# A change to a kernel

A Trainium2 kernel in raw Bass. Each change is traced through the code before it is run; then its result is given, and at the end why.

## The inputs

From the reference program:

~~~python
kernel_name = 'mk_seq_preln_d1_jaxref_r4_ec02d0'
~~~

The reference program's inputs, by name, type and shape:

~~~text
L0_attn_x: float32 [8, 1024, 256]
L0_attn_w_qkv: float32 [768, 256]
L0_attn_w_out: float32 [256, 256]
L0_attn_b_out: float32 [256]
L0_ffn_norm1_w: float32 [256]
L0_ffn_norm2_w: float32 [256]
L0_ffn_Wq: float32 [256, 256]
L0_ffn_Wdkv: float32 [128, 256]
L0_ffn_Wuk: float32 [256, 128]
L0_ffn_Wuv: float32 [256, 128]
L0_ffn_Wo: float32 [256, 256]
L0_ffn_ln_g: float32 [128]
L0_ffn_ln_b: float32 [128]
L0_ffn_gate_w: float32 [4, 256]
L0_ffn_gate_b: float32 [4]
L0_ffn_W1: float32 [4, 1024, 256]
L0_ffn_b1: float32 [4, 1024]
L0_ffn_W2: float32 [4, 256, 1024]
L0_ffn_b2: float32 [4, 256]
~~~

## The kernel

This version passes the check below. Parts that the changes do not touch are left out, as marked.

~~~python
from contextlib import ExitStack
import concourse.bass as bass
from concourse import mybir
P = 128
D = 256
HEADS, HD = 16, 16
LAT = 128
EXPERTS, HID = 4, 1024
B, T = 8, 1024
TT = T // P
DC = D // P
HC = HID // P
HALF = 512
GROUP = 4
GROUPS = HEADS // GROUP
VC = P // GROUP
PARTS = 3
TERMS = [(0, 0), (1, 0), (2, 0), (0, 1), (1, 1), (0, 2)]
STACK = len(TERMS) * HD
SCALE = 1.0 / 4.0
MASKED = -1e30
SLOTS = 3
UNROLL = 17
TILES = -(-(B * TT + EXPERTS - 1) // UNROLL) * UNROLL
GATHERED = 4
F32 = mybir.dt.float32
I32 = mybir.dt.int32
U32 = mybir.dt.uint32
BF16 = mybir.dt.bfloat16
ALU = mybir.AluOpType
ACT = mybir.ActivationFunctionType
AX_X = mybir.AxisListType.X
ROOT_GUESS = 0x5F3759DF
STEPS = []
for _h in range(2):
    for _kb in range(4 * _h + 4):
        _lo = max(_kb * P, _h * HALF)
        STEPS.append((_h, _kb, _lo, (_h + 1) * HALF - _lo))
NSTEP = len(STEPS)
NALL = GROUPS * NSTEP
SCORE_SLOTS = [1 if w <= HALF // 2 else 2 for _, _, _, w in STEPS]
UNITS = [("q", 0), ("k", 0), ("q", 1), ("k", 1)]
def closes(s):
    i = s % NSTEP
    return i == NSTEP - 1 or STEPS[i + 1][0] != STEPS[i][0]
def project_first(q):
    items = [(0, ("getx", q)), (0, ("table", 0, q)), (9, ("stat", 0, 0, q)), (10, ("stat", 0, 1, q)), (10, ("root", 0, q)),
             (11, ("norm", 0, 0, q)), (12, ("norm", 0, 1, q)), (13, ("turn", "xt0", 0, q)),
             (14, ("turn", "xt0", 1, q))]
    for u in range(len(UNITS)):
        at = (20, 23, 33, 39)[u]
        items += [(at, ("proj", 0, u, q)), (at + 1, ("split", 0, u, 0, 0, q)), (at + 1, ("swap", 0, u, q)),
                  (at + 1, ("sine", 0, u, q)), (at + 2, ("split", 0, u, 0, 1, q)), (at + 2, ("cosine", 0, u, q)),
                  (at + 2, ("split", 0, u, 1, 0, q)), (at + 3, ("parts", 0, u, 0, q)), (at + 3, ("split", 0, u, 1, 1, q)),
                  (at + 4, ("parts", 0, u, 1, q))]
    items += [(36, ("v", 0, 0, q)), (37, ("v", 0, 1, q))]
    return sorted(items, key=lambda x: x[0])
def project_second(q):
    items = [(0, ("turn", "yt0", 0, q)), (1, ("turn", "yt0", 1, q)), (1, ("table", 1, q)),
             (13, ("residual", q)), (16, ("op", 0, 0, q)), (18, ("op", 0, 1, q)),
             (19, ("stat", 1, 0, q)), (20, ("stat", 1, 1, q)), (20, ("root", 1, q)),
             (21, ("root", 4, q)), (21, ("norm", 1, 0, q)), (22, ("norm", 1, 1, q)),
             (23, ("turn", "xt1", 0, q)), (24, ("turn", "xt1", 1, q)), (25, ("lat", q)), (26, ("stat", 3, 0, q)),
             (26, ("stat", 3, 1, q)), (27, ("root", 3, q)), (28, ("norm", 3, 1, q)),
             (29, ("turn", "lt", 0, q)), (44, ("v", 1, 0, q)), (46, ("v", 1, 1, q))]
    for at, u in ((26, 0), (30, 1), (33, 2), (36, 3)):
        items += [(at, ("proj", 1, u, q)), (at + 1, ("swap", 1, u, q)), (at + 1, ("sine", 1, u, q)),
                  (at + 2, ("cosine", 1, u, q)), (at + 2, ("split", 1, u, 1, 0, q)), (at + 3, ("split", 1, u, 1, 1, q)),
                  (at + 4, ("parts", 1, u, 1, q))]
    return sorted(items, key=lambda x: x[0])
def finish(q):
    return [(2, ("turn", "yt1", 0, q)), (3, ("turn", "yt1", 1, q)), (3, ("op", 1, 0, q)), (5, ("op", 1, 1, q)),
            (5, ("stat", 2, 0, q)), (6, ("stat", 2, 1, q)), (6, ("root", 2, q)),
            (7, ("norm", 2, 0, q)), (7, ("norm", 2, 1, q)), (8, ("sum", q)), (8, ("turn", "xt2", 0, q)),
            (9, ("turn", "xt2", 1, q)), (10, ("gate", q)), (11, ("pick", q)), (12, ("rows", q))]
LARGE = ()
def spread(own, others):
    items, done = [], 0
    for n, item in enumerate(own):
        upto = (n + 1) * len(others) // len(own)
        now = others[done:upto]
        if now and now[0][0] in LARGE:
            items.append(("begin", now[0]))
        items += [item] + now
        done = upto
    return items
def attention(a, q, beside):
    items = []
    beside = list(beside)
    for s in range(NALL):
        g, i = divmod(s, NSTEP)
        half = STEPS[i][0]
        own = [("num", a, s, k, q) for k in range(SCORE_SLOTS[i])]
        late = own[1:] if a == 0 and i < NSTEP - 1 else []
        own = own[:len(own) - len(late)]
        if a == 0:
            per = 16 // (4 * half + 4)
            at = per * (i - 4 * half)
            dens = [("den", a, g, n % GROUP, 4 * half + n // GROUP, q) for n in range(at, at + per)]
            early = per if i == NSTEP - 1 else per // 2
            own += dens[:early]
        if s >= 1:
            own.append(("pv", a, s - 1, q))
        if s >= 2 and closes(s - 2):
            own.append(("ot", a, (s - 2) // NSTEP, STEPS[(s - 2) % NSTEP][0], q))
        own += late
        if a == 0:
            own += dens[early:]
        now = []
        while beside and beside[0][0] <= s:
            now.append(beside.pop(0)[1])
        items += spread(own, now)
    items += [("pv", a, NALL - 1, q), ("ot", a, GROUPS - 1, 1, q)]
    return items + [x for _, x in beside]
def maxima(g, q, at):
    blocks = ([(j, qb) for j in range(0, GROUP, 2) for qb in range(TT // 2)]
              + [(j, qb) for j in range(GROUP) for qb in range(TT // 2, TT)])
    return ([(at + n // 4, ("max", 1, g, j, qb, q)) for n, (j, qb) in enumerate(blocks)]
            + [(at + 5, ("mx", 1, g, q)), (at + 5, ("maxrow", g, q))])
def merged(*lists):
    return sorted((x for items in lists for x in items), key=lambda x: x[0])
def second_attention(q, others):
    beside = [(0, ("group", 1, 1, q)), (NSTEP, ("group", 1, 2, q)), (2 * NSTEP, ("group", 1, 3, q))]
    for g in range(1, GROUPS):
        beside += maxima(g, q, NSTEP * (g - 1) + 2)
    return attention(1, q, merged(beside, others))
def items_of_start():
    alone = lambda part: [x for _, x in part]
    values = [(0, ("v", 0, 0, 1)), (0, ("v", 0, 1, 1))]
    groups = [(0, ("group", 0, 1, 0)), (NSTEP, ("group", 0, 2, 0)), (2 * NSTEP, ("group", 0, 3, 0))]
    return (alone(project_first(0)) + [("group", 0, 0, 0)]
            + attention(0, 0, merged(groups, [x for x in project_first(1) if x[1][0] != "v"]))
            + alone(values) + [("group", 0, 0, 1)])
def items_of_loop():
    groups = [(0, ("group", 0, 1, 1)), (NSTEP, ("group", 0, 2, 1)), (2 * NSTEP, ("group", 0, 3, 1)),
              (3 * NSTEP, ("group", 1, 0, 0))]
    return (attention(0, 1, merged(finish(-1), project_second(0), groups, maxima(0, 0, 3 * NSTEP + 3)))
            + second_attention(0, merged(project_first(2), [(3 * NSTEP, ("group", 0, 0, 2))])))
def items_of_end():
    alone = lambda part: [x for _, x in part]
    return (alone(merged(finish(-1), project_second(0))) + [("group", 1, 0, 0)] + alone(maxima(0, 0, 0))
            + second_attention(0, []) + alone(finish(0)))
class Plan:
    USE_SLOT = ("turn", "proj", "swap", "v", "num", "den", "max", "op", "lat", "gate")
    def __init__(self, items):
        self.items = items
        self.first_of = {}
        def number(test):
            return {x: n for n, x in enumerate(x for x in items if test(x))}
        self.begun = {x[1] for x in items if x[0] == "begin"}
        uses = [x[1] if x[0] == "begin" else x for x in items if x not in self.begun]
        self.slot = {x: n for n, x in enumerate(x for x in uses if x[0] in self.USE_SLOT)}
        self.bank = number(lambda x: x[0] in ("ot", "mx"))
        self.pv = number(lambda x: x[0] == "pv")
        self.half = number(lambda x: x[0] == "pv" and closes(x[2]))
        self.unit = number(lambda x: x[0] == "proj")
        self.swap = number(lambda x: x[0] == "swap")
        self.cosine = number(lambda x: x[0] == "cosine")
        self.job = number(lambda x: x[0] == "split" and x[4] == 1)
        self.root = number(lambda x: x[0] == "root")
        self.normed = number(lambda x: x[0] == "norm" and x[2] == 1)
        self.pick = number(lambda x: x[0] == "pick")
        self.mx = number(lambda x: x[0] == "mx")
        self.getx = number(lambda x: x[0] == "getx")
        self.residual = number(lambda x: x[0] == "residual")
        self.table = number(lambda x: x[0] == "table")
        self.rows = number(lambda x: x[0] == "rows")
        self.at = {x: n for n, x in enumerate(items)}
        self.stacked, self.maxed, count, mcount = {}, {}, [0, 0], [0, 0]
        for x in items:
            if x[0] == "group":
                count[x[2] % 2] += 18 if x[1] == 0 else 9
                self.stacked[x[1:]] = count[x[2] % 2]
            if x[0] == "maxrow":
                mcount[x[1] % 2] += 1
                self.maxed[x[1:]] = mcount[x[1] % 2]
        self.stack_total, self.max_total = count, mcount
    def job_of(self, a, u, rotated, q):
        return self.job.get(("split", a, u, rotated, 1, q))
    def last_before(self, kind_test, item):
        n = self.at[item]
        found = [x for x in self.items[:n] if kind_test(x)]
        return found[-1] if found else None
def build(nc, x, wqkv, wout, bout, norms, wq, wdkv, wuk, wuv, wo, lnp, gate, gate_b, w1, b1, w2, b2,
          cos, sin, perm, ident_f, ident_b, mask_b, before, starts, tile_ids, token_ids, no_token, zero_row, out):
    rows = nc.dram_tensor("rows", ((B + 1) * T + 1, 2 * D), F32, kind="Internal").ap()
    chosen = nc.dram_tensor("chosen", (B + 1, P, TT, EXPERTS), F32, kind="Internal").ap()
    build_sequences(nc, x, wqkv, wout, bout, norms, wq, wdkv, wuk, wuv, wo, lnp, gate, gate_b,
                    cos, sin, perm, ident_f, ident_b, mask_b, rows, chosen)
    build_experts(nc, rows, chosen, norms, w1, b1, w2, b2, ident_f, before, starts, tile_ids, token_ids, no_token,
                  zero_row, out)
def build_sequences(nc, x, wqkv, wout, bout, norms, wq, wdkv, wuk, wuv, wo, lnp, gate, gate_b,
                    cos, sin, perm, ident_f, ident_b, mask_b, rows, chosen):
    scratch = nc.dram_tensor("head_parts", (6, HEADS, PARTS, HD, T), BF16, kind="Internal").ap()
    max_scratch = nc.dram_tensor("max_parts", (2, PARTS, GROUP, T), BF16, kind="Internal").ap()
    with ExitStack() as ctx:
        def sb(name, shape, dt=F32):
            return ctx.enter_context(nc.sbuf_tensor(name, shape, dt))
        def sem(name):
            return ctx.enter_context(nc.semaphore(name))
        slots = [ctx.enter_context(nc.psum_tensor(f"slot{i}", [P, 2 * HALF], F32)) for i in range(SLOTS)]
        o_bank = ctx.enter_context(nc.psum_tensor("o_bank", [P, HALF], F32))
        t_bank = ctx.enter_context(nc.psum_tensor("t_bank", [P, HALF], F32))
        wqkv_sb = sb("wqkv_sb", [P, DC, 3 * D])
        wout_sb = sb("wout_sb", [P, DC, D])
        wq_sb = sb("wq_sb", [P, DC, D])
        wdkv_sb = sb("wdkv_sb", [P, DC, LAT])
        wuk_sb = sb("wuk_sb", [P, D])
        wuv_sb = sb("wuv_sb", [P, D])
        wo_sb = sb("wo_sb", [P, DC, D])
        gate_sb = sb("gate_sb", [P, DC, EXPERTS])
        bout_sb = sb("bout_sb", [P, D])
        gate_b_sb = sb("gate_b_sb", [P, EXPERTS])
        norms_sb = sb("norms_sb", [P, 2, DC])
        ln_sb = sb("ln_sb", [P, 2])
        perm_sb = sb("perm_sb", [P, 2, P])
        idf = sb("idf", [P, P])
        idb = sb("idb", [P, P], BF16)
        mask_sb = sb("mask_sb", [P, 2, P], BF16)
        table_sb = sb("table_sb", [P, 2, T])
        xs = sb("xs", [P, TT, D])
        y0 = sb("y0", [P, TT, D])
        xn = sb("xn", [P, TT, D])
        zs = sb("zs", [P, TT, D])
        xt = sb("xt", [P, DC, T])
        tmp = sb("tmp", [P, 4 * T])
        qs = [tmp[:, 0:T], tmp[:, T:2 * T]]
        y0t = tmp[:, 0:DC * T].rearrange("p (c n) -> p c n", c=DC)
        cosq = tmp[:, 2 * T:3 * T]
        rot = tmp[:, 3 * T:4 * T]
        rest = sb("rest", [P, T])
        parts = sb("parts", [P, 2, PARTS, T], BF16)
        vs = [sb(f"vs{a}", [P, TT, HEADS, HD + 1]) for a in range(2)]
        plain = sb("plain", [P, 2, 2, GROUP * T], BF16)
        turned = sb("turned", [P, 2, 2, GROUP * T], BF16)
        x_plain = plain[:, 0, 0, :].bitcast(F32).rearrange("p (t d) -> p t d", t=TT)
        prob = sb("prob", [P, 2, GROUP * HALF])
        o_sb = sb("o_sb", [P, 2, HALF])
        sums = sb("sums", [P, TT, HEADS])
        recip = sb("recip", [P, 16])
        stats = sb("stats", [P, TT, 6])
        mv = sb("mv", [P, TT, 2])
        t8 = sb("t8", [P, 6, TT])
        xn_flat = xn[:].rearrange("p t d -> p (t d)")
        latn, latt = xn_flat[:, 0:T], xn_flat[:, T:2 * T]
        maxes = sb("maxes", [P, GROUP * TT])
        mrow = sb("mrow", [GROUP * TT, 2, P])
# ... lines 248 to 252 left out
        values_padded = sem("values_padded")
        ones_written = sem("ones_written")
        slot_filled = [sem(f"slot_filled{i}") for i in range(SLOTS)]
        slot_drained = [sem(f"slot_drained{i}") for i in range(SLOTS)]
        v_step = sem("v_step")
        x_landed = sem("x_landed")
        residual_landed = sem("residual_landed")
        table_landed = sem("table_landed")
        normed = sem("normed")
        bias_added = sem("bias_added")
        cos_done = sem("cos_done")
        rot_done = sem("rot_done")
        split_done = sem("split_done")
        onehot_ready = sem("onehot_ready")
        parts_out = [sem(f"parts_out{i}") for i in range(2)]
        stack_in = [sem(f"stack_in{i}") for i in range(2)]
        pv_done = sem("pv_done")
        o_drained = sem("o_drained")
        t_filled = sem("t_filled")
        t_drained = sem("t_drained")
        max_split = sem("max_split")
        max_out = sem("max_out")
        max_in = [sem(f"max_in{i}") for i in range(2)]
        rows_out = sem("rows_out")
        in_loop = ([v_step, x_landed, residual_landed, table_landed, normed, bias_added,
                    cos_done, rot_done, split_done, onehot_ready, pv_done, o_drained, t_filled, t_drained,
                    max_split, max_out, rows_out] + slot_filled + slot_drained + parts_out + stack_in + max_in)
        consts = [(wqkv_sb, wqkv), (idf, ident_f), (idb, ident_b), (mask_sb, mask_b), (perm_sb, perm)]
        late_consts = [(wout_sb, wout), (wq_sb, wq), (wdkv_sb, wdkv), (wuk_sb, wuk), (wuv_sb, wuv), (wo_sb, wo),
                       (gate_sb, gate), (bout_sb, bout), (gate_b_sb, gate_b), (norms_sb, norms), (ln_sb, lnp)]
        with nc.Block(no_gpsimd_drain=True) as block:
            @block.sync
            def _(sp):
                for dst, src in consts:
                    sp.dma_start(dst[:], src).then_inc(s_const, 16)
                sp.wait_ge(s_const, 16 * len(consts))
            @block.vector
            def _(dve):
                for a in range(2):
                    nc.vector.memset(vs[a][:, :, :, HD:HD + 1], 1.0).then_inc(values_padded, 1)
                nc.vector.memset(o_bank[:], 0.0).then_inc(values_padded, 1)
                for tensor in (xn, zs):
                    nc.vector.memset(tensor[:], 0.0).then_inc(values_padded, 1)
                dve.wait_ge(values_padded, 5)
            @block.gpsimd
            def _(pool):
                for par in range(2):
                    nc.gpsimd.memset(turned[STACK:STACK + PARTS, par, 1, :], 1.0).then_inc(ones_written, 1)
                pool.wait_ge(ones_written, 2)
        def run(items, b, starts=False):
            plan = Plan(items)
            xin = xs if starts else x_plain
            def filled(eng, key):
                n = plan.slot[key]
                eng.wait_ge(slot_filled[n % SLOTS], n // SLOTS + 1)
                return slots[n % SLOTS]
            def wait_drained(eng, key):
                n = plan.slot[key]
                eng.wait_ge(slot_drained[n % SLOTS], n // SLOTS + 1)
            def drained(key):
                return slot_drained[plan.slot[key] % SLOTS]
            def wait_normed(eng, which, q):
                eng.wait_ge(normed, plan.normed[("norm", which, 1, q)] + 1)
            def x_of(q):
                return x[bass.ds(b + q, 1)].rearrange("b (t p) d -> p (b t) d", p=P)
            def unit_before(n):
                return next(k for k, m in plan.unit.items() if m == n - 2)
            with nc.Block(no_gpsimd_drain=True) as block:
                @block.sync
                def _(sp):
                    def load_stack(dst, row, g, side, par):
                        h0 = GROUP * g
                        at = 0
                        for term in ([[0, 1, 2], [0, 1], [0]] if side == 0 else [[0], [0], [0], [1], [1], [2]]):
                            n = len(term) * HD
                            src = scratch[row, h0:h0 + GROUP, term[0]:term[-1] + 1].rearrange("h t d n -> (t d) h n")
                            sp.dma_start(dst[at:at + n, :].rearrange("p (h n) -> p h n", h=GROUP),
                                         src).then_inc(stack_in[par], 16)
                            at += n
                    out_count = [0, 0]
                    for item in items:
                        kind, q = item[0], item[-1]
                        if kind == "getx":
                            prior = plan.last_before(lambda k: k[0] == "pv" and k[1] == 0, item)
                            if prior:
                                sp.wait_ge(pv_done, plan.pv[prior] + 1)
                            turn = plan.last_before(lambda k: k[0] == "turn" and k[1] == "xt0", item)
                            if turn:
                                filled(sp, turn)
                            sp.dma_start(xin[:, :, :], x_of(q)).then_inc(x_landed, 16)
                        elif kind == "residual":
                            if plan.last_before(lambda k: k[0] == "rows", item):
                                sp.wait_ge(rows_out, 48)
                            sp.dma_start(xs[:], x_of(q)).then_inc(residual_landed, 16)
                        elif kind == "table":
                            prior = plan.last_before(lambda k: k[0] == "cosine", item)
                            if prior:
                                sp.wait_ge(rot_done, plan.cosine[prior] + 1)
                            sp.dma_start(table_sb[:, 0, :], cos[item[1]]).then_inc(table_landed, 16)
                            sp.dma_start(table_sb[:, 1, :], sin[item[1]]).then_inc(table_landed, 16)
                        elif kind == "parts":
                            a, u, rotated = item[1:4]
                            tensor, blk = UNITS[u]
                            job = plan.job_of(a, u, rotated, q)
                            row = 4 * a + 2 * rotated * (1 - a) + (tensor == "k")
                            sp.wait_ge(split_done, job + 1)
                            for g in range(GROUPS):
                                last = plan.last_before(lambda k: k[0] == "group" and k[1:3] == (a, g), item)
                                if last and last[3] != q:
                                    sp.wait_ge(stack_in[g % 2], 16 * plan.stacked[last[1:]])
                            for t in range(PARTS):
                                sp.dma_start(scratch[row, 8 * blk:8 * blk + 8, t],
                                             parts[:, job % 2, t, :]).then_inc(parts_out[job % 2], 16)
                            out_count[job % 2] += 16 * PARTS
                        elif kind == "group":
                            if starts and item == ("group", 0, 0, 0):
                                for dst, src in late_consts:
                                    sp.dma_start(dst[:], src).then_inc(s_const, 16)
                            a, g = item[1:3]
                            par = g % 2
                            prior = plan.last_before(lambda k: k[0] == "pv" and k[2] // NSTEP % 2 == par
                                                     and k[2] % NSTEP == NSTEP - 2, item)
                            if prior:
                                sp.wait_ge(pv_done, plan.pv[prior] + 1)
                            for i in range(2):
                                if out_count[i]:
                                    sp.wait_ge(parts_out[i], out_count[i])
                            if a == 0:
                                turn = plan.last_before(lambda k: k[0] == "turn" and k[1] == "xt0", item)
                                if turn and par == 0:
                                    filled(sp, turn)
                                for side in range(2):
                                    load_stack(plain[:, par, side], side, g, side, par)
                            for side in range(2):
                                load_stack(turned[:, par, side], 2 + 2 * a + side, g, side, par)
                        elif kind == "maxrow":
                            g = item[1]
                            par = g % 2
                            n = plan.mx[("mx", 1, g, q)]
                            sp.wait_ge(max_split, n + 1)
                            for t in range(PARTS):
                                sp.dma_start(max_scratch[par, t].rearrange("j (r n) -> (j r) n", n=P),
                                             mpart[:, t, :]).then_inc(max_out, 16)
                            sp.wait_ge(max_out, 16 * PARTS * (n + 1))
                            sp.dma_start(turned[STACK:STACK + PARTS, par, 0, :].rearrange("p (h n) -> p h n", h=GROUP),
                                         max_scratch[par]).then_inc(max_in[par], 16)
                        elif kind == "rows":
                            rows_q = rows[0:(B + 1) * T].rearrange("(b t p) c -> b p t c", b=B + 1, p=P)
                            rows_q = rows_q[bass.ds(b + q + 1, 1)].rearrange("b p t c -> (b p) t c")
                            wait_normed(sp, 2, q)
                            sp.dma_start(rows_q[:, :, 0:D], xn[:]).then_inc(rows_out, 16)
                            sp.wait_ge(onehot_ready, plan.pick[("pick", q)] + 1)
                            sp.dma_start(chosen[bass.ds(b + q + 1, 1)].rearrange("b p t e -> (b p) t e"),
                                         onehot[:]).then_inc(rows_out, 16)
                            sp.dma_start(rows_q[:, :, D:2 * D], xs[:]).then_inc(rows_out, 16)
                    if starts:
                        sp.wait_ge(s_const, 16 * (len(consts) + len(late_consts)))
                    for i in range(2):
                        if out_count[i]:
                            sp.wait_ge(parts_out[i], out_count[i])
                        if plan.stack_total[i]:
                            sp.wait_ge(stack_in[i], 16 * plan.stack_total[i])
                        if plan.max_total[i]:
                            sp.wait_ge(max_in[i], 16 * plan.max_total[i])
                    if plan.rows:
                        sp.wait_ge(rows_out, 48 * len(plan.rows))
                    if plan.getx:
                        sp.wait_ge(x_landed, 16 * len(plan.getx))
                    if plan.residual:
                        sp.wait_ge(residual_landed, 16 * len(plan.residual))
                    if plan.table:
                        sp.wait_ge(table_landed, 32 * len(plan.table))
                @block.tensor
                def _(pe):
                    def take(key):
                        n = plan.slot[key]
                        if n >= SLOTS:
                            pe.wait_ge(slot_drained[n % SLOTS], n // SLOTS)
                        return slots[n % SLOTS]
                    def give(key, ins):
                        ins.then_inc(slot_filled[plan.slot[key] % SLOTS], 1)
                    def part_of(key, part, n):
                        if key not in plan.begun:
                            return range(n)
                        return range(n // 2) if part == 0 else range(n // 2, n)
                    def turn(key, part):
                        what, c, q = key[1:]
                        if what == "xt0":
                            wait_normed(pe, 0, q)
                            src = lambda t: xin[:, t, c * P:(c + 1) * P]
                        elif what == "yt0":
                            src = lambda t: y0[:, t, c * P:(c + 1) * P]
                        elif what == "lt":
                            wait_normed(pe, 3, q)
                            src = lambda t: latn[:, t * P:(t + 1) * P]
                        else:
                            if what == "xt1":
                                wait_normed(pe, 1, q)
                            elif what == "xt2":
                                wait_normed(pe, 2, q)
                            else:
                                last_ot = plan.last_before(lambda k: k[0] == "ot" and k[1] == 1, key)
                                if last_ot:
                                    pe.wait_ge(t_drained, plan.bank[last_ot] + 1)
                            src = lambda t: xn[:, t, c * P:(c + 1) * P]
                        slot = take(key)
                        for t in part_of(key, part, TT):
                            last = nc.tensor.transpose(slot[:, t * P:(t + 1) * P], src(t), idf[:])
                        if part:
                            give(key, last)
                    def project(key, part):
                        a, u, q = key[1:]
                        tensor, blk = UNITS[u]
                        if a == 1 and tensor == "k":
                            wait_drained(pe, ("turn", "lt", 0, q))
                        else:
                            for c in range(DC):
                                wait_drained(pe, ("turn", f"xt{a}", c, q))
                        slot = take(key)
                        for half in part_of(key, part, 2):
                            cols = slice(half * HALF, (half + 1) * HALF)
                            if a == 1 and tensor == "k":
                                pairs = [(wuk_sb[:, blk * P:(blk + 1) * P], latt[:, cols])]
                            elif a == 1:
                                pairs = [(wq_sb[:, c, blk * P:(blk + 1) * P], xt[:, c, cols]) for c in range(DC)]
                            else:
                                at = (tensor == "k") * D + blk * P
                                pairs = [(wqkv_sb[:, c, at:at + P], xt[:, c, cols]) for c in range(DC)]
                            for c, (w, r) in enumerate(pairs):
                                last = nc.tensor.matmul(slot[:, cols], w, r, start=c == 0, stop=c == len(pairs) - 1)
                        if part:
                            give(key, last)
                    def swap(key):
                        a, u, q = key[1:]
                        wait_drained(pe, ("proj", a, u, q))
                        slot = take(key)
                        for half in range(2):
                            cols = slice(half * HALF, (half + 1) * HALF)
                            last = nc.tensor.matmul(slot[:, cols], perm_sb[:, a, :], qs[plan.swap[key] % 2][:, cols],
                                                    start=True, stop=True)
                        give(key, last)
                    def token_rows(key, part, l, w, width):
                        slot = take(key)
                        per = 2 * HALF // width
                        first = per * key[-2] if isinstance(key[-2], int) else 0
                        for i in part_of(key, part, per):
                            n = len(w)
                            for c in range(n):
                                last = nc.tensor.matmul(slot[:, i * width:(i + 1) * width], l(c, first + i), w[c],
                                                        start=c == 0, stop=c == n - 1)
                        if part:
                            give(key, last)
                    def channels(c, t):
                        return xt[:, c, t * P:(t + 1) * P]
                    def head(buf, par, side, j, rows_):
                        return buf[0:rows_, par, side, j * T:(j + 1) * T]
                    for item in items:
# ... lines 510 to 513 left out
                        if kind == "turn":
                            turn(item, part)
                        elif kind == "proj":
                            project(item, part)
                        elif kind == "swap":
                            swap(item)
                        elif kind == "v":
                            if item[1] == 0:
# ... lines 522 to 547 left out
                        elif kind == "num":
# ... lines 549 to 564 left out
                            for k in range(heads):
# ... lines 566 to 568 left out
                                last = nc.tensor.matmul(
                                    dst, head(turned, g % 2, 1, j, rows_)[:, kb * P:(kb + 1) * P],
                                    head(turned, g % 2, 0, j, rows_)[:, lo:lo + w], start=True, stop=not diagonal)
                                if diagonal:
                                    last = nc.tensor.matmul(dst[:, 0:P], idb[:], mask_sb[:, 0, :],
                                                            start=False, stop=True)
                            give(item, last)
                        elif kind == "den":
# ... lines 577 to 582 left out
                            give(item, last)
                        elif kind == "max":
                            g, j, qb = item[2:5]
                            if j == 0 and qb == 0:
# ... lines 587 to 625 left out
                        elif kind == "mx":
                            wait_drained(pe, ("max", 1, item[2], GROUP - 1, TT - 1, q))
                            if plan.bank[item] >= 1:
                                pe.wait_ge(t_drained, plan.bank[item])
                            nc.tensor.transpose(t_bank[0:GROUP * TT, 0:P], maxes[:, :], idf[:]).then_inc(t_filled, 1)
                @block.scalar
                def _(act):
                    for item in items:
                        kind, q = item[0], item[-1]
                        if starts and kind in ("turn", "proj", "v"):
                            continue
                        if kind == "turn" and item[1] == "xt0":
                            slot = filled(act, item)
                            nc.scalar.activation(xt[:, item[2], :], slot[:], ACT.Copy).then_inc(drained(item), 1)
                        elif kind == "proj" and item[1] == 0:
                            n = plan.unit[item]
                            if n >= 2:
                                _, a2, u2, q2 = unit_before(n)
                                filled(act, ("swap", a2, u2, q2))
                                act.wait_ge(cos_done, n - 1)
                                if a2 == 0:
# ... lines 647 to 673 left out
                        elif kind == "pv" and closes(item[2]) and item[1] == 1:
                            n = plan.half[item]
                            act.wait_ge(pv_done, plan.pv[item] + 1)
                            if n >= 2:
                                last = plan.last_before(lambda k: k[0] == "ot", item)
                                before = plan.last_before(lambda k: k[0] == "ot", last) or last
                                act.wait_ge(t_filled, plan.bank[before] + 1)
                            nc.scalar.activation(o_sb[:, n % 2, :], o_bank[:], ACT.Copy).then_inc(o_drained, 1)
                @block.gpsimd
                def _(pool):
                    for item in items:
                        kind, q = item[0], item[-1]
                        if kind == "residual":
                            pool.wait_ge(residual_landed, 16 * (plan.residual[item] + 1))
                            nc.gpsimd.tensor_tensor(xs[:], xs[:], bout_sb[:].unsqueeze(1).to_broadcast([P, TT, D]),
                                                    ALU.add).then_inc(bias_added, 1)
                        elif kind == "proj":
                            n = plan.unit[item]
                            wait_drained(pool, item)
                            tables = plan.last_before(lambda k: k[0] == "table", item)
                            pool.wait_ge(table_landed, 32 * (plan.table[tables] + 1))
                            if n >= 1:
                                pool.wait_ge(rot_done, n)
                            nc.gpsimd.tensor_tensor(cosq, qs[n % 2], table_sb[:, 0, :], ALU.mult).then_inc(cos_done, 1)
                @block.vector
                def _(dve):
                    steps = [0]
                    def link(ins):
                        steps[0] += 1
                        ins.then_inc(v_step, 1)
                        dve.wait_ge(v_step, steps[0])
                    def token_stats(which, part, q):
                        if which == 0 and part == 0:
                            dve.wait_ge(x_landed, 16 * (plan.getx[("getx", q)] + 1))
                        src = {0: lambda t: xin[:, t, :], 1: lambda t: xs[:, t, :], 2: lambda t: zs[:, t, :],
                               3: lambda t: latn[:, t * P:(t + 1) * P]}[which]
                        for t in range(4 * part, 4 * part + 4):
                            ins = nc.vector.bn_stats(stats[:, t, :], src(t))
                        link(ins)
                        for t in range(4 * part, 4 * part + 4):
                            ins = nc.vector.bn_aggr(mv[:, t, :], stats[:, t, :])
                        link(ins)
# ... lines 716 to 741 left out
                    def norm(item):
# ... lines 743 to 767 left out
                        else:
                            link(ins)
                    def split(item):
                        a, u, rotated, second, q = item[1:]
                        job = plan.job_of(a, u, rotated, q)
                        n = plan.unit[("proj", a, u, q)]
                        par = job % 2
                        src = rot if rotated else qs[n % 2]
                        if not second:
                            if not rotated:
                                wait_drained(dve, ("proj", a, u, q))
                            if job >= 2:
                                dve.wait_ge(parts_out[par], 16 * PARTS * (job // 2))
                            link(nc.vector.tensor_copy(parts[:, par, 0, :], src))
                            link(nc.vector.tensor_tensor(rest[:], src, parts[:, par, 0, :], ALU.subtract))
                        else:
                            link(nc.vector.tensor_copy(parts[:, par, 1, :], rest[:]))
                            nc.vector.tensor_tensor(parts[:, par, 2, :], rest[:], parts[:, par, 1, :],
                                                    ALU.subtract).then_inc(split_done, 1)
                            dve.wait_ge(split_done, job + 1)
                    for item in items:
# ... lines 789 to 807 left out
                        elif kind == "lat":
                            slot = filled(dve, item)
                            nc.vector.tensor_copy(latn, slot[:]).then_inc(drained(item), 1)
                            wait_drained(dve, item)
                        elif kind == "proj" and (item[1] == 1 or starts):
                            n = plan.unit[item]
                            if n >= 2:
                                filled(dve, ("swap", *unit_before(n)[1:]))
                                dve.wait_ge(cos_done, n - 1)
                            slot = filled(dve, item)
                            nc.vector.tensor_copy(qs[n % 2], slot[:]).then_inc(drained(item), 1)
                        elif kind == "sine":
                            key = ("swap", *item[1:])
                            tables = plan.last_before(lambda k: k[0] == "table", item)
                            dve.wait_ge(table_landed, 32 * (plan.table[tables] + 1))
                            slot = filled(dve, key)
                            nc.vector.tensor_tensor(rot, slot[:], table_sb[:, 1, :], ALU.mult).then_inc(drained(key), 1)
                        elif kind == "cosine":
                            wait_drained(dve, ("swap", *item[1:]))
                            n = plan.cosine[item]
                            dve.wait_ge(cos_done, n + 1)
                            nc.vector.tensor_tensor(rot, rot, cosq, ALU.add).then_inc(rot_done, 1)
                            dve.wait_ge(rot_done, n + 1)
                        elif kind == "split":
                            split(item)
                        elif kind == "v" and (item[1] == 1 or starts):
                            a, h = item[1:3]
# ... lines 835 to 855 left out
                        elif kind == "pick":
# ... lines 857 to 860 left out
                            for e in range(1, EXPERTS):
                                ins = nc.vector.tensor_tensor(onehot[:, :, e], onehot[:, :, e], top[:], ALU.is_gt)
                                if e < EXPERTS - 1:
                                    link(ins)
                                    link(nc.vector.tensor_tensor(top[:], top[:], onehot[:, :, e], ALU.max))
                            ins.then_inc(onehot_ready, 1)
                            dve.wait_ge(onehot_ready, plan.pick[item] + 1)
                        elif kind == "max":
                            g, j, qb = item[2:5]
                            slot = filled(dve, item)
# ... lines 871 to 917 left out
def build_experts(nc, rows, chosen, norms, w1, b1, w2, b2, ident_f, before, starts, tile_ids, token_ids, no_token,
                  zero_row, out):
    table = nc.dram_tensor("token_of_slot", (P * TILES, 1), U32, kind="Internal").ap()
    out_rows = out.rearrange("b t d -> (b t) d")
    NT = B * TT
    with ExitStack() as ctx:
        def sb(name, shape, dt=F32):
            return ctx.enter_context(nc.sbuf_tensor(name, shape, dt))
        def sem(name):
            return ctx.enter_context(nc.semaphore(name))
        def pb(name, shape):
            return ctx.enter_context(nc.psum_tensor(name, shape, F32))
# ... lines 930 to 986 left out
        y_added = sem("y_added")
        consts = [(norms_sb, norms), (idf, ident_f), (before_sb, before), (starts_sb, starts),
                  (tile_ids_sb, tile_ids), (token_ids_sb, token_ids)]
        with nc.Block() as block:
            @block.sync
            def _(sp):
                for dst, src in consts:
                    sp.dma_start(dst[:], src).then_inc(s_const, 16)
                sp.dma_start(oh[:].rearrange("p (b t) e -> p b t e", b=B),
                             chosen[1:].rearrange("b p t e -> p b t e")).then_inc(s_const, 16)
                sp.dma_start(table.rearrange("(p t) o -> p (t o)", p=P), no_token).then_inc(table_cleared, 16)
                sp.dma_start(rows[(B + 1) * T:], zero_row).then_inc(table_cleared, 16)
                for e in range(EXPERTS):
# ... lines 1000 to 1003 left out
                sp.wait_ge(scattered, 16 * NT)
                sp.dma_start(tokens[:], table.rearrange("(p t) o -> p (t o)", p=P)).then_inc(tokens_in, 16)
                sp.wait_ge(tokens_in, 16)
            @block.tensor
            def _(pe):
                pe.wait_ge(s_const, 16 * (len(consts) + 1))
                oh_flat = oh[:].rearrange("p t e -> p (t e)")
                nc.tensor.matmul(h_ps[:, 0:NT * EXPERTS], before_sb[:, 0, :], oh_flat, start=True, stop=True)
                nc.tensor.matmul(h_ps[:, HALF:HALF + NT * EXPERTS], before_sb[:, 1, :], oh_flat,
                                 start=True, stop=True).then_inc(ranked, 1)
# ... lines 1014 to 1016 left out
                def link(ins):
                    steps[0] += 1
                    ins.then_inc(d_step, 1)
                    dve.wait_ge(d_step, steps[0])
# ... lines 1021 to 1059 left out
            def _(pool):
                pool.wait_ge(placed, 1)
                pool.wait_ge(table_cleared, 32)
                for t in range(NT):
                    pool.indirect_dma_start(table, bass.IndirectOffsetOnAxis(ap=place[:, t:t + 1], axis=0),
                                            token_ids_sb[:, t:t + 1], None).then_inc(scattered, 16)
        in_loop = ([now_ready, x_turned, x_drained, h_made, h_drained, h_turned, ht_drained, y_made, y_based, y_added])
        def over_rounds(r, i, n):
            return r * (16 * len(range(i, UNROLL, GATHERED))) + 16 * n
# ... lines 1069 to 1072 left out
                    def gather(k):
                        if k >= GATHERED:
                            pool.wait_ge(y_added, k - GATHERED + 1)
                        pool.indirect_dma_start(
                            xg[:, k % GATHERED, :], None, rows,
                            bass.IndirectOffsetOnAxis(ap=now[:, k:k + 1], axis=0)).then_inc(gathered[k % GATHERED], 16)
                    def store(k):
                        pool.wait_ge(y_added, k + 1)
                        pool.indirect_dma_start(
                            out_rows, bass.IndirectOffsetOnAxis(ap=now_out[:, k:k + 1], axis=0),
                            yo[:, k % GATHERED, :], None, bounds_check=B * T - 1,
                            oob_is_err=False).then_inc(stored[k % GATHERED], 16)
# ... lines 1085 to 1097 left out
                    def turn_x(k):
                        pe.wait_ge(gathered[k % GATHERED], over_rounds(r, k % GATHERED, k // GATHERED + 1))
                        if k >= 2:
                            pe.wait_ge(x_drained, k - 1)
                        for c in range(DC):
                            last = nc.tensor.transpose(x_ps[k % 2][:, c * P:(c + 1) * P],
                                                       xg[:, k % GATHERED, c * P:(c + 1) * P], idf[:])
                        last.then_inc(x_turned, 1)
                    def hidden(k, e):
                        pe.wait_ge(x_drained, k + 1)
                        if k >= 1:
                            pe.wait_ge(h_drained, k)
                        for half in range(2):
                            for c in range(DC):
                                w = w1_sb[:, bass.ds(e, 1), c * HID + half * HALF:c * HID + (half + 1) * HALF]
                                last = nc.tensor.matmul(h_ps[:, half * HALF:(half + 1) * HALF],
                                                        xgt[:, k % 2, c * P:(c + 1) * P],
                                                        w.rearrange("p e n -> p (e n)"), start=c == 0, stop=c == DC - 1)
                        last.then_inc(h_made, 1)
                    def turn_h(k):
                        pe.wait_ge(h_drained, k + 1)
                        if k >= 1:
                            pe.wait_ge(ht_drained, k)
                        for c in range(HC):
                            last = nc.tensor.transpose(ht_ps[:, c, :], hs[:, k % 2, c * P:(c + 1) * P], idf[:])
                        last.then_inc(h_turned, 1)
                    def outputs(k, e):
                        pe.wait_ge(ht_drained, k + 1)
                        if k >= 2:
                            pe.wait_ge(y_added, k - 1)
                        for c in range(HC):
                            w = w2_sb[:, bass.ds(e, 1), c * D:(c + 1) * D]
                            last = nc.tensor.matmul(y_ps[k % 2][:, 0:D], hst[:, k % 2, c, :],
                                                    w.rearrange("p e n -> p (e n)"), start=c == 0, stop=c == HC - 1)
                        last.then_inc(y_made, 1)
# ... lines 1133 to 1148 left out
                    def move_x(k):
                        act.wait_ge(x_turned, k + 1)
                        if k >= 2:
                            act.wait_ge(h_made, k - 1)
                        for c in range(DC):
                            ins = nc.scalar.activation(xgt[:, k % 2, c * P:(c + 1) * P], x_ps[k % 2][:, c * P:(c + 1) * P],
                                                       ACT.Copy, scale=norms_sb[:, 1, c:c + 1])
                        ins.then_inc(x_drained, 1)
# ... lines 1157 to 1191 left out
def kernel(L0_attn_x, L0_attn_w_qkv, L0_attn_w_out, L0_attn_b_out, L0_ffn_norm1_w, L0_ffn_norm2_w, L0_ffn_Wq,
# ... lines 1193 to 1198 left out
    def chunked(w):
        w = np.asarray(w)
        return np.ascontiguousarray(w.T.reshape(-1, P, w.shape[0]).transpose(1, 0, 2))
    def columns(v):
        v = np.asarray(v)
        v = v.reshape(*v.shape[:-1], -1, P)
        return np.ascontiguousarray(np.moveaxis(v, -1, 0))
    def every_partition(v):
        return np.ascontiguousarray(np.broadcast_to(np.asarray(v), (P, np.asarray(v).shape[-1])))
# ... lines 1208 to 1225 left out
    at = np.arange(P)
    keys_first = np.where(at[:, None] > at[None, :], MASKED, 0.0)
    mask = np.stack([keys_first, keys_first.T], 1)
    before = np.stack([at[:, None] < at[None, :], np.ones((P, P), bool)], 1).astype(f32)
    NT = B * TT
    token_ids = (T + at[:, None] + P * np.arange(NT)[None, :]).astype(np.uint32)
    W1, W2 = np.asarray(L0_ffn_W1), np.asarray(L0_ffn_W2)
    arrays = {
# ... lines 1234 to 1243 left out
        "b2": np.broadcast_to(np.asarray(L0_ffn_b2), (P, EXPERTS, D)),
        "before": before, "starts": every_partition(np.arange(NT, dtype=f32) * P),
        "tile_ids": every_partition(np.arange(TILES, dtype=f32)), "token_ids": token_ids,
        "no_token": np.full((P, TILES), (B + 1) * T, np.uint32), "zero_row": np.zeros((1, 2 * D), f32),
# ... lines 1248 to 1252 left out
    for name, a in arrays.items():
        arrays[name] = a = np.ascontiguousarray(a)
        args[name] = nc.dram_tensor("in_" + name, a.shape, mybir.dt.from_np(a.dtype), kind="ExternalInput").ap()
    out = nc.dram_tensor("out_x", (B, T, D), F32, kind="ExternalOutput").ap()
# ... lines 1257 to 1260 left out
~~~

## The check

Each version is built for the chip and then run in the instruction-level simulator with its race detector on. The run must end, and the outputs must be finite and agree with the reference within bounds. A version can fail by a data race, a semaphore race, a deadlock, NaN or inf, wrong values, a read of memory that it has not written, or a refusal by the build. The simulator fills memory that was never written with NaN and refuses most reads of bytes that still belong to an earlier tile. The race detector takes semaphore waits and drains, with what follows from them, as order. Queue order serves between TensorE's matmuls and transposes, except in the row-tile case below; on another engine it does not order a compute instruction's write after an earlier compute instruction's read, whatever the distance. It also counts as data races, when nothing orders them, two engines on one PSUM bank and 32-partition quadrant, reads included; two matmuls from different row tiles of one tiling mode into one bank and quadrant; and two Pool instructions in which different Q7 cores both read or both write the same 16 partitions, the cores being counted from each operand's start partition. A wait on an engine's compute instruction covers its earlier compute instructions. Most reads of SBUF or PSUM bytes last written under another tensor's name are refused, padding included.

## Change 1, to the kernel above

~~~diff
--- before.py
+++ after.py
@@ -128,8 +128,12 @@
     alone = lambda part: [x for _, x in part]
     values = [(0, ("v", 0, 0, 1)), (0, ("v", 0, 1, 1))]
     groups = [(0, ("group", 0, 1, 0)), (NSTEP, ("group", 0, 2, 0)), (2 * NSTEP, ("group", 0, 3, 0))]
-    return (alone(project_first(0)) + [("group", 0, 0, 0)]
-            + attention(0, 0, merged(groups, [x for x in project_first(1) if x[1][0] != "v"]))
+    later = [x for x in project_first(0) if x[1][0] in ("proj", "swap", "sine", "cosine", "split", "parts")
+             and UNITS[x[1][2]][1] == 1]
+    before = [x for x in project_first(0) if x not in later]
+    later = [(max(0, at - 33), item) for at, item in later]
+    return (alone(before) + [("group", 0, 0, 0)]
+            + attention(0, 0, merged(groups, later, [x for x in project_first(1) if x[1][0] not in ("v", "table")]))
             + alone(values) + [("group", 0, 0, 1)])
 def items_of_loop():
     groups = [(0, ("group", 0, 1, 1)), (NSTEP, ("group", 0, 2, 1)), (2 * NSTEP, ("group", 0, 3, 1)),
@@ -365,7 +369,7 @@
                                              parts[:, job % 2, t, :]).then_inc(parts_out[job % 2], 16)
                             out_count[job % 2] += 16 * PARTS
                         elif kind == "group":
-                            if starts and item == ("group", 0, 0, 0):
+                            if starts and item == ("group", 0, 2, 0):
                                 for dst, src in late_consts:
                                     sp.dma_start(dst[:], src).then_inc(s_const, 16)
                             a, g = item[1:3]
~~~

### Trace

1. The diff, hunk by hunk.
 - `items_of_start`: the q=0 work of units 2 and 3 (kinds proj, swap, sine, cosine, split, parts) leaves the serial prefix and is put beside `attention(0, 0, ...)` with its times lowered by 33. Touched: `slots`, `qs`, `cosq`, `rot`, `rest`, `parts`, `scratch`, and all counters that `Plan` derives.
 - Same hunk: `("table", 0, 1)` is dropped from the start. Touched: `table_sb`, `table_landed`.
 - `group` on SP: `late_consts` loads are issued at `("group", 0, 2, 0)` instead of `("group", 0, 0, 0)`. Touched: `s_const` and eleven constant tensors.

2. List arithmetic. `before` is evaluated while `later` still holds the original times, so `x not in later` filters properly. Field 2 is `u` for every kind listed, and `UNITS[u][1] == 1` picks u=2,3. Unit 2 lands at proj 0, split/swap/sine 1, cosine 2, parts 3 and 4. Unit 3 lands at proj 6, swap 7, cosine 8, parts 9 and 10. No item is lost or doubled.

3. Do groups read scratch heads that are not yet written? `parts` writes `scratch[row, 8 * blk:8 * blk + 8, t]`. Groups 0 and 1 read heads 0-3 and 4-7, all blk 0, from units 0 and 1. At `("group", 0, 0, 0)` jobs 0..3 are out, so `out_count` is [96, 96] and SP waits for both. Group 2 sits at 12 (NSTEP = 4+8), group 3 at 24. The last unit 3 parts is at 10, so at group 2 jobs 0..7 give [192, 192], again the full totals. Every read follows its writes.

4. Does the new write of heads 8-15 collide with group 0/1 loads in flight? For q=0, `last[3] != q` is false, so no `stack_in` wait is made. The loads cover `h0:h0 + GROUP`, ending at head 7 in each row, and the writes begin at head 8. The ranges are disjoint in DRAM, so none is needed.

5. `parts` buffers. Job 4 (unit 2 plain, at 1) waits `parts_out[0] >= 96`, the total of jobs 0 and 2, both issued in the prefix. Job 6 (at 7) waits 144, supplied by job 4's parts at 3. SP issues job 6 only after `split_done >= 7`, so it cannot fill that count early. q=1 unit 0 at 20 becomes job 8 and waits 192, with job 6's parts at 9.

6. `qs`, `rot`, `cosq`. Unit n=2 on DVE (the `starts` branch) waits for unit 0's swap fill and `cos_done >= 1`; earlier splits were waited through `link` and `split_done`. n=3 needs `cos_done >= 2`, which Pool gives after `rot_done >= 1`. n=4 (q=1, at 20) needs unit 2's swap and `cos_done >= 3`. Unit 2's rotated split ends at 3, before unit 3's sine at 7 rewrites `rot`. Closed by these waits.

7. `xt` now lives longer: is it overwritten before units 2 and 3 read it? The q=1 turns are at 13 and 14; projections are at 0 and 6. DVE evacuates a turn after `filled`, and the Trainium skill states that matmuls complete in program order, so that fill covers the earlier projections' reads. The q=1 `getx` at 0 writes `xs`, whose last reader, the second `xt0` turn of q=0, is waited by `filled(sp, turn)`; projections read `xt`, not `xs`.

8. `vs[0]` is now filled last in the prefix. The first `pv` is at s=1. At s=0 one num, four dens and a proj all take slots, and the third take after `("v", 0, 1, 0)` waits for its drain. Even without the omitted pv lines, PE has observed the values drained.

9. Dropped table. q=1 would have loaded `cos[0]` and `sin[0]` again, the same arrays. `last_before` finds `("table", 0, 0)`, index 0, so DVE and Pool wait 32; the final SP wait is 32 * 1. No rewrite of `table_sb` occurs in the start block, so units 2 and 3 and q=1 read the right rows.

10. Deadlock. SP order: group 1 (no earlier odd-group pv, so only parts waits), `getx`, unit 2 parts, unit 3 parts, then group 2 waiting for pv step 10, listed at s=11. Slot numbers follow the new list on all engines, ring of 3. Every printed wait names an earlier item or an earlier step of the same item, so no cycle forms.

11. Late constants. Norm 0 of q=0 already ran before the old load point, so that path cannot need them; `op`, `lat`, `gate` and `a == 1` projections are absent from the start. The item `("group", 0, 2, 0)` exists exactly once, and the closing wait is `16 * (len(consts) + len(late_consts))` = 256. Norm and root bodies are partly left out; nothing printed reads late constants here.

12. Weighing. The arithmetic is unchanged and no bank assignment is new beyond slot rotation. The riskiest new access is group 2's load of heads 8-11 from scratch written during attention, closed by `sp.wait_ge(parts_out[i], out_count[i])` at 192. The forecast is a pass.

Verdict before the run: it passes the check (chance of passing: 91 in 100).

### Result

The version passed the check.

## Why change 1 passed

A near version failed with a data race:

~~~text
RaceCondition: Single-core race (core 0)
READ(table_sb) without proper synchronization with prior op WRITE(table_sb) that updates table_landed to 48, but this READ only waited on table_landed >= 32. The prior op is SDMA packets on HWDGE queue of SP (qSPDynamicHW) engines 0,1,2,3,4,5,6,7,8,9,10,11,12,13,14,15 (#57 on engine 0).
Prior Instruction I-154 :  SP DMACopy wait:S[rot_done]>=2 out=[dt.float32@table_sb_set:[[2048, 128], [1, 1024]]] in=[dt.float32@in_cos_set:[[1024, 128], [1, 1024]]] queue=qSPDynamicHW mode=Copy oob_is_err=True cce_op=AluOpType.bypass single_packet=False ant_dge_precooked=True  update:S[table_landed]+=16
[cut]
~~~

From that version to this one:

~~~diff
--- before.py
+++ after.py
@@ -134,5 +134,5 @@
     later = [(max(0, at - 33), item) for at, item in later]
     return (alone(before) + [("group", 0, 0, 0)]
-            + attention(0, 0, merged(groups, later, [x for x in project_first(1) if x[1][0] != "v"]))
+            + attention(0, 0, merged(groups, later, [x for x in project_first(1) if x[1][0] not in ("v", "table")]))
             + alone(values) + [("group", 0, 0, 1)])
 def items_of_loop():
~~~

The easiest break is `table_sb`. The change puts q=0's units 2 and 3 beside `attention(0, 0, ...)`, where q=1's `("table", 0, 1)` stood at time 0. The stable sort in `merged` lists unit 2's `proj` first. Pool therefore finds `("table", 0, 0)` and reads `table_sb[:, 0, :]` after `table_landed >= 32`.

In the near version SP then reloads the tables. The last `cosine` listed before the reload is unit 1's, so SP waits only for `rot_done >= 2`. That does not cover unit 2's Pool multiply. The message shows this wait on I-154, the `in_cos` copy that brings `table_landed` to 48, against a read that waited for 32. The message does not print the reader; likely it is Pool's `cosq` multiply for unit 2. The bytes would have been identical, but the access is unordered.

Filtering with `not in ("v", "table")` removes the reload, so all start-block readers use the single load and wait for 32. Both sequences use the same `cos[0]` and `sin[0]`. In the original kernel all q=0 cosines preceded q=1's table item, so its `rot_done` wait covered every reader.

The deciding rule comes from the message and the code: a rewrite must be ordered after earlier reads.

The moved scratch traffic also holds: group 2 waits for `parts_out` at 192 on both semaphores.

On a chip. No chip run of this version is shown, and a pass in the simulator leaves that open.

The trace in hindsight. The forecast was right. Step 9 decided it: with no second load, every reader in the start block waits for 32 and nothing rewrites `table_sb`. It did not trace what the kept load would have done to unit 2.

Step 8 is false in "At s=0 one num": the width is 512, `SCORE_SLOTS` gives 2, and `late` puts the second there too, so there are two nums and four dens. Its conclusion stands.

The recounts of 96, 144, 192, 16 * 36 and 256 agree with the code. Step 7 partly relied on the left-out DVE evacuation of the turns, and step 11 on the partly left-out norm and root bodies. The pass settles both doubts for the simulator only.

To carry over. When work is moved past the reload of a shared buffer, compare the count that the reload waits for with every reader listed before it. Here the latest listed `cosine` was older than unit 2's already listed `proj`.
